# A change to a kernel

A Trainium2 kernel in raw Bass. Each change is traced through the code before it is run; then its result is given, and at the end why.

## The inputs

From the reference program:

~~~python
kernel_name = 'mk_xattn_ffn_d4_seqx_r4_e49ff5'
~~~

The reference program's inputs, by name, type and shape:

~~~text
x: float32 [8, 256, 256]
ctx_2048: float32 [8, 256, 512]
mask_BxS2_if0: int32 [8, 256]
mask_BxS2_fk1: float32 [8, 256]
L0_xattn_W_in: float32 [256, 256]
L0_xattn_b_in: float32 [256]
L0_xattn_g_res: float32 [256]
L0_xattn_g_init: float32 [512]
L0_ffn_g_info: float32 [12, 2, 256]
L0_ffn_W_qkv: float32 [256, 768]
L0_ffn_W_proj: float32 [256, 256]
L0_ffn_b_proj: float32 [256]
L1_xattn_w_qkv: float32 [768, 256]
L1_xattn_w_proj: float32 [256, 256]
L1_xattn_b_proj: float32 [256]
L1_ffn_router_w: float32 [8, 256]
L1_ffn_w1: float32 [256, 3072]
L1_ffn_w2: float32 [3072, 256]
L2_xattn_Wq: float32 [256, 1024]
L2_xattn_Wkv: float32 [512, 2048]
L2_xattn_null_kv: float32 [2, 64]
L2_xattn_Wout: float32 [1024, 256]
L2_xattn_ln_scale: float32 [256]
L2_xattn_ln_bias: float32 [256]
L2_ffn_k0: bool [512, 1024]
L2_ffn_k1: bool [1024, 1024]
L2_ffn_k2: bool [1024, 256]
L2_ffn_s0: float32 []
L2_ffn_s1: float32 []
L2_ffn_s2: float32 []
L3_xattn_W_src: float32 [512, 512]
L3_xattn_b_src: float32 [512]
L3_xattn_W_tgt: float32 [256, 256]
L3_xattn_b_tgt: float32 [256]
L3_xattn_W_out: float32 [256, 512]
L3_xattn_b_out: float32 [256]
L3_ffn_in_proj_w: float32 [768, 256]
L3_ffn_in_proj_b: float32 [768]
L3_ffn_out_proj_w: float32 [256, 256]
L3_ffn_out_proj_b: float32 [256]
L3_ffn_ln1_g: float32 [256]
L3_ffn_ln1_b: float32 [256]
L3_ffn_ln2_g: float32 [256]
L3_ffn_ln2_b: float32 [256]
L3_ffn_wg: float32 [256, 8]
L3_ffn_w1: float32 [8, 256, 1024]
L3_ffn_b1: float32 [8, 1024]
L3_ffn_w2: float32 [8, 1024, 256]
L3_ffn_b2: float32 [8, 256]
~~~

## The kernel

This version passes the check below. Parts that the changes do not touch are left out, as marked.

~~~python
from contextlib import ExitStack
import math
import numpy as np
import concourse.bass as bass
from concourse import mybir
STAGES = 8
F32 = mybir.dt.float32
BF16 = mybir.dt.bfloat16
I32 = mybir.dt.int32
U32 = mybir.dt.uint32
U8 = mybir.dt.uint8
ALU = mybir.AluOpType
ACT = mybir.ActivationFunctionType
AX = mybir.AxisListType
ds = bass.ds
B, N, D = 8, 256, 256
T = B * N
P = 128
KD = D // P
GT = 512
NG = T // GT
# ... lines 22 to 28 left out
def shape_constants():
# ... lines 30 to 32 left out
    parts["ident"] = (p == f)
# ... lines 34 to 47 left out
    parts["iota8"] = np.broadcast_to(np.arange(8)[None, :], (P, 8))
# ... lines 49 to 54 left out
CONST_AT, _ = shape_constants()
CONST_COLS = sum(n for _, n in CONST_AT.values())
class Program:
    pass
def feature_rows(w):
    return w.rearrange("(k p) m -> p k m", p=P)
def build(nc, A, out):
    top = ExitStack()
    with top:
        g = Program()
        g.nc, g.A = nc, A
        def sb(name, shape, dt=F32, ctx=top):
            return ctx.enter_context(nc.sbuf_tensor(name, shape, dt))
        g.used = []
        def sem(name):
            s = nc.alloc_semaphore(name=name)
            g.used.append(s)
            return s
# ... lines 73 to 76 left out
        g.sb, g.sem = sb, sem
        g.bank = [top.enter_context(nc.psum_tensor(f"bank{i}", [P, 512], F32)) for i in range(8)]
        g.X = sb("X", [P, KD, T])
        g.XN = sb("XN", [P, KD, T])
# ... lines 81 to 84 left out
        g.ln_cent = sb("ln_cent", [P, 2, KD, GT])
        g.ln_sq = sb("ln_sq", [P, 2, KD, GT])
        g.ln_std = sb("ln_std", [P, 2, 4])
        g.ln_rstd = sb("ln_rstd", [P, 2, 4])
        g.ln_rm = sb("ln_rm", [P, 2, 3, 4])
        g.hold = sb("hold", [P, 1])
        g.pool_hold = sb("pool_hold", [P, 1])
        g.onesb = sb("onesb", [P, P], BF16)
        start_phase(g)
        if STAGES >= 1:
            depool_layer(g)
            end_layer()
        if STAGES >= 2:
            register_attention_layer(g)
            end_layer()
        if STAGES >= 3:
# ... lines 101 to 107 stand in the diff
            null_attention_layer(g)
            end_layer()
        if STAGES >= 6:
            layer_norm_phase(g, "n2f")
            sign_ffn_layer(g)
            end_layer()
        if STAGES >= 7:
            masked_attention_layer(g)
            end_layer()
        if STAGES >= 8:
            position_attention_layer(g)
            end_layer()
        store_phase(g, out)
def hold_pool(g, po):
    return po.tensor_tensor(g.pool_hold[:], g.eps5[:], g.eps6[:], ALU.add)
def start_phase(g):
    nc = g.nc
    loaded = g.sem("start_loaded")
    g.made = made = nc.alloc_semaphore(name="start_made")
    with nc.Block() as block:
        @block.sync
        def _(sp):
            sp.dma_start(g.cst[:], g.A["const"]).then_inc(loaded, 16)
            sp.dma_start(g.X[:], feature_rows(g.A["x"])).then_inc(loaded, 16)
            sp.wait_ge(loaded, 32)
        @block.vector
        def _(v):
            v.memset(g.eps5[:], EPS).then_inc(made, 1)
            v.memset(g.eps6[:], 1e-6).then_inc(made, 1)
            v.memset(g.onesb[:], 1.0).then_inc(made, 1)
def store_phase(g, out):
    nc = g.nc
    stored = g.sem("stored")
    with nc.Block() as block:
        @block.sync
        def _(sp):
            sp.dma_start(feature_rows(out), g.X[:]).then_inc(stored, 16)
            sp.wait_ge(stored, 16)
def layer_norm_phase(g, tag, src=None, dst=None, gain=None, shift=None, resid=None, rms_gain=None, eps=None,
                     prefetch=None, prepare=None, by_position=False):
    nc = g.nc
    src = g.X if src is None else src
    dst = g.XN if dst is None else dst
    eps = g.eps5 if eps is None else eps
    ident, mean = g.c("ident"), g.c("mean")
    names = ["mean_ready", "centred", "squared", "var_ready", "std_ready", "rstd_ready", "spread", "normed"]
    S = Program()
    (S.mean_ready, S.centred, S.squared, S.var_ready, S.std_ready, S.rstd_ready, S.spread, S.normed) = (
        g.sem(f"{tag}_{n}") for n in names)
    rm = g.sem(f"{tag}_rms_step")
    rmstd = g.sem(f"{tag}_rms_std")
    written = g.sem(f"{tag}_written")
    with nc.Block() as block:
        if prefetch is not None:
            @block.sync
            def _(sp):
                prefetch(sp)
        if prepare is not None:
            @block.gpsimd
            def _(po):
                prepare(po)
        @block.tensor
        def _(pe):
            with pe.Fori(0, NG // 2) as pair:
                gi = 2 * pair
                for j in range(2):
                    for k in range(KD):
                        mm = pe.matmul(g.bank[j][:], mean, src[:, k, ds((gi + j) * GT, GT)],
                                       start=(k == 0), stop=(k == KD - 1))
                    mm.then_inc(S.mean_ready, 1)
                for j in range(2):
                    pe.wait_ge(S.squared, gi + j + 1)
# ... lines 180 to 184 left out
                for j in range(2):
# ... lines 186 to 189 left out
                    mm.then_inc(S.spread, 1)
        @block.scalar
        def _(act):
            with act.Fori(0, NG // 2) as pair:
                gi = 2 * pair
                for j in range(2):
                    act.wait_ge(S.centred, gi + j + 1)
                    act.activation(g.ln_sq[:, j], g.ln_cent[:, j], ACT.Square).then_inc(S.squared, 1)
# ... lines 198 to 206 left out
        def _(v):
            with v.Fori(0, NG // 2) as pair:
# ... lines 209 to 214 left out
                for j in range(2):
                    v.wait_ge(S.std_ready, gi + j + 1)
                    if rms_gain is None:
                        v.reciprocal(g.ln_rstd[:, j], g.ln_std[:, j]).then_inc(S.rstd_ready, 1)
                    else:
                        v.reciprocal(g.ln_std[:, j], g.ln_std[:, j]).then_inc(rm, 1)
# ... lines 221 to 226 left out
                        v.reciprocal(g.ln_rm[:, j, 1], g.ln_rm[:, j, 1]).then_inc(S.normed, 1)
# ... lines 228 to 231 left out
                for j in range(2):
                    v.wait_ge(S.spread, gi + j + 1)
                    for k in range(KD):
# ... lines 235 to 246 left out
                        else:
                            done = v.scalar_tensor_tensor(g.ln_sq[:, j, k], g.ln_cent[:, j, k], gain[:, k:k + 1],
                                                          g.bank[4 + j][:], ALU.mult, ALU.mult)
                            done.then_inc(S.normed, 1)
# ... lines 251 to 258 left out
def depool_layer(g):
    nc, A = g.nc, g.A
    ident, iota, chan = g.c("ident"), g.c("iota"), g.c("chan")
    with ExitStack() as ctx:
        sb = lambda n, s, dt=F32: g.sb("dp_" + n, s, dt, ctx)
# ... lines 264 to 278 left out
        loaded, s1, tr, ct, cp = (g.sem("dp_" + n) for n in ("loaded", "step", "turned", "hits", "plugs"))
        with nc.Block() as block:
            @block.sync
            def _(sp):
                sp.dma_start(lens[:], A["mask_BxS2_if0"]).then_inc(loaded, 16)
                sp.dma_start(W[:], feature_rows(A["L0_xattn_W_in"])).then_inc(loaded, 16)
                sp.dma_start(bias[:], A["L0_xattn_b_in_col"]).then_inc(loaded, 16)
                sp.dma_start(gres[:], A["L0_xattn_g_res_col"]).then_inc(loaded, 16)
                sp.dma_start(ginit[:], A["L0_xattn_g_init"][0:D].unsqueeze(0).to_broadcast([P, D])).then_inc(loaded, 16)
                sp.wait_ge(loaded, 80)
            @block.tensor
            def _(pe):
                pe.wait_ge(s1, 6)
                for c in range(2):
                    mm = pe.transpose(g.bank[0][:, c * B:(c + 1) * B], ends[:, c * P:(c + 1) * P], ident[0:B, 0:B])
                mm.then_inc(tr, 1)
                with pe.Fori(0, B) as b:
                    pe.wait_ge(ct, 2 * b + 2)
                    for c in range(2):
                        mm = pe.matmul(g.bank[1][:, 0:N], g.onesb[:], hit[:, c], start=(c == 0), stop=(c == 1))
                    mm.then_inc(tr, 1)
            @block.vector
            def _(v):
# ... lines 302 to 305 left out
                v.tensor_tensor_scan(ends[:], lensf[:], zeros[0:B], 0.0, ALU.add, ALU.add).then_inc(s1, 1)
                v.wait_ge(s1, 3)
                v.tensor_scalar(ends[:], ends[:], -1.0, None, ALU.add).then_inc(s1, 1)
# ... lines 309 to 311 left out
                v.tensor_tensor(ends[:], ends[:], wrap[:], ALU.add).then_inc(s1, 1)
# ... lines 313 to 315 left out
                with v.Fori(0, B) as b:
                    v.tensor_copy(col[:].unsqueeze(2), endsT[:, :, ds(b, 1)]).then_inc(cp, 1)
                    v.wait_ge(cp, 4 * b + 1)
                    for c in range(2):
                        v.tensor_scalar(hit[:, c], iota, col[:, c:c + 1], None, ALU.is_equal).then_inc(ct, 1)
                    v.wait_ge(tr, b + 2)
                    v.tensor_scalar(bnd[:], g.bank[1][:, 0:N], 1.0, None, ALU.min).then_inc(cp, 1)
                    v.wait_ge(cp, 4 * b + 2)
                    v.tensor_tensor_scan(count[:], bnd[:], zeros[:], 0.0, ALU.add, ALU.add).then_inc(cp, 1)
                    v.wait_ge(cp, 4 * b + 3)
                    v.tensor_scalar(plug[:, ds(b * N, N)], count[:], -1.0, 0.0, ALU.add, ALU.max).then_inc(cp, 1)
                    v.wait_ge(cp, 4 * b + 4)
# ... lines 328 to 336 left out
        ld = [g.sem(f"dq_loaded{j}") for j in range(2)]
        aged, dec, sums, std, rec, us, mm2, done = (g.sem("dq_" + n) for n in (
            "aged", "decayed", "sums", "std", "rec", "patches", "out_ready", "group_done"))
        with nc.Block() as block:
            @block.sync
            def _(sp):
                def load(gi, j):
                    sp.dma_start(cx[:, j], A["ctx_tok"][ds(gi * GT, GT), :].rearrange("(t p) d -> p t d", p=P))\
                      .then_inc(ld[j], 16)
                load(0, 0)
                load(1, 1)
                with sp.Fori(0, NG // 2 - 1) as pair:
                    gi = 2 * pair
                    for j in range(2):
                        sp.wait_ge(done, gi + j + 1)
                        load(gi + j + 2, j)
            @block.scalar
            def _(act):
                with act.Fori(0, NG // 2) as pair:
                    g0 = 2 * pair
                    for j in range(2):
# ... lines 358 to 362 left out
                        act.activation(rs[:], ss[:], ACT.Sqrt, scale=1.0 / DC, bias=g.eps5[:]).then_inc(std, 1)
                        act.wait_ge(aged, 4 * gi + 4)
                        act.activation(gd[:], age[:], ACT.Exp, scale=-DT, bias=0.0).then_inc(dec, 1)
                        act.wait_ge(done, gi + 1)
            @block.vector
            def _(v):
                with v.Fori(0, NG // 2) as pair:
                    g0 = 2 * pair
                    for j in range(2):
                        gi = g0 + j
                        pl = plug[:, ds(gi * GT, GT)]
                        for c in range(2):
                            v.tensor_scalar(age[:, c], pl, chan[:, 2 + c:3 + c], 0.0, ALU.add, ALU.max).then_inc(aged, 1)
# ... lines 376 to 378 left out
                        v.reciprocal(rs[:], rs[:]).then_inc(rec, 1)
# ... lines 380 to 390 left out
                        o.then_inc(done, 1)
                        v.wait_ge(done, gi + 1)
            @block.tensor
            def _(pe):
                with pe.Fori(0, NG) as gi:
# ... lines 396 to 406 left out
                    pe.wait_ge(done, gi + 1)
def attention_stream(g, ctx, tag, heads, dh, groups, keys, front, front_at, q_of, k_of, v_of, slot_of, project, finish,
                     wl, n_weights, mask=None, own_keys=False, load=None, n_loads=0, load_after=None, null=None, reg=None):
    nc = g.nc
    ident = g.c("ident")
# ... lines 412 to 424 left out
    sb = lambda n, s, dt=F32: g.sb(f"{tag}_{n}", s, dt, ctx)
# ... lines 426 to 431 left out
    spreadS = sb("spread", [P, 2, 512])
    outT = sb("outT", [P, OC, N])
    (scored, maxed, exped, turned, copied_v, copied_a, ready, freed_v, freed_a, valued, inverted, widened, scaled) = (
        g.sem(f"{tag}_{n}") for n in ("scored", "maxed", "exped", "turned", "copied_by_vector", "copied_by_scalar",
                                      "shared_ready", "freed_by_vector", "freed_by_scalar", "valued", "inverted",
                                      "widened", "scaled"))
    ld = [g.sem(f"{tag}_loaded{j}") for j in range(2)] if n_loads else None
    S = [g.bank[u] for u in range(4)]
# ... lines 440 to 443 left out
    if null is not None:
# ... lines 445 to 448 left out
        null_taken, null_scaled = g.sem(tag + "_null_taken"), g.sem(tag + "_null_scaled")
    if reg is not None:
        RN = 16 * REG
        rq0 = sb("rq0", [P, KD, REG])
        rq = sb("rq", [P, KD, 16, REG])
        rp = sb("rp", [RN, N])
# ... lines 455 to 497 left out
    def wait_front(eng, b):
        for who in "va":
            taken = [("front", b, k) for k in range(len(front)) if front[k][0] == who]
# ... lines 501 to 505 left out
    with nc.Block() as block:
        @block.sync
        def _(sp):
            if n_loads:
                for b in range(B):
                    if b >= 2:
                        load_after(sp, b - 2, ready, ready_at, valued, R)
                    for d in load(sp, b):
                        d.then_inc(ld[b % 2], 16)
            sp.wait_ge(wl, 16 * n_weights)
# ... lines 516 to 529 left out
        def _(pe):
# ... lines 531 to 552 left out
            def turn(n, f):
                fill = FILLS * n + f
                last = f if NB == 4 else 2 * f + 1
                pe.wait_ge(exped, 4 * n + last + 1)
                if fill >= 2:
                    pe.wait_ge(copied_v if f % 2 == 0 else copied_a, (fill - 2) // 2 + 1)
                for j in range(4):
                    u, blk = (f, j) if NB == 4 else (2 * f + j // 2, j % 2)
                    c0 = (blk // KC) * keys + (blk % KC) * P
                    mm = pe.transpose(TB[f % 2][:, j * P:(j + 1) * P], prob[:, n % 2, u, c0:c0 + P], ident)
                mm.then_inc(turned, 1)
# ... lines 564 to 586 left out
            def shared(use):
# ... lines 588 to 596 left out
                elif use[0] == "spread":
# ... lines 598 to 600 left out
                    for m in range(2):
                        for i in range(2):
                            mm = pe.matmul(bank[:, m * N + i * P:m * N + (i + 1) * P],
                                           wide[:, f % 2, i, m * hc:(m + 1) * hc].rearrange("p h d -> p (h d)"),
                                           ident, start=True, stop=True)
# ... lines 606 to 741 left out
        def _(v):
            v.wait_ge(wl, 16 * n_weights)
            def maxima(n, u):
                v.wait_ge(scored, 4 * n + u + 1)
                v.tensor_reduce(nmax[:, n % 2, u], S[u][:, 0:W].rearrange("p (h k) -> p h k", h=per),
                                AX.X, ALU.max, negate=True).then_inc(maxed, 1)
            def copy_turned(n, f):
                v.wait_ge(turned, FILLS * n + f + 1)
                o = pT[:, n // 2 % 2, 4 * f:4 * f + 4, n % 2] if GA == 4 else pT[:, n % 2, :, f]
                v.tensor_copy(o, TB[f % 2][:].rearrange("p (j q) -> p j q", j=4)).then_inc(copied_v, 1)
            def invert(f):
                v.wait_ge(exped, 4 * RF * (f + 1))
                v.reciprocal(inv[:, f % 2], sums[:, f % 2]).then_inc(inverted, 1)
# ... lines 755 to 766 left out
            def scale(f):
                b, fb = divmod(f, FB)
                v.wait_ge(valued, RF // VR * (f + 1))
                wait_freed(v, ("spread", f))
                v.tensor_tensor(outT[:, 2 * fb:2 * fb + 2].rearrange("p m q -> p (m q)"), O[:], spreadS[:, f % 2],
                                ALU.mult).then_inc(scaled, 1)
                if reg is not None:
                    wait_freed(v, ("reg", b, 3))
                    v.wait_ge(scaled, 2 * f + 1)
                    v.tensor_tensor(outT[:, :, 0:REG], outT[:, :, 0:REG], rout[:], ALU.add).then_inc(scaled, 1)
            def reg_queries(b):
                wait_front(v, b)
                v.tensor_tensor(rq0[:], reg["q"](0, b), reg["q"](1, b), ALU.add).then_inc(reg_made, 1)
# ... lines 780 to 784 left out
            def shared(use):
                bank = shared_bank(use)
                if use[0] == "reg" and use[2] == 0:
                    v.wait_ge(ready, ready_at[use])
                    v.tensor_reduce(rst[:, 0:1], bank[0:RN, 0:N], AX.X, ALU.max, negate=True).then_inc(reg_maxed, 1)
# ... lines 790 to 806 left out
                if use[0] == "reg" and use[2] == 1:
                    v.wait_ge(freed_a, freed_at[("reg", use[1], 0)])
                    v.reciprocal(rst[:, 2:3], rst[:, 1:2]).then_inc(reg_inverted, 1)
# ... lines 810 to 843 left out
def register_attention_layer(g):
    nc, A = g.nc, g.A
    with ExitStack() as ctx:
        sb = lambda n, s, dt=F32: g.sb("ra_" + n, s, dt, ctx)
# ... lines 848 to 850 left out
        wl, wp = g.sem("rs_weights"), g.sem("ra_weights")
        qm = sb("qm", [P, T], BF16)
        km = sb("km", [P, B, 2, N], BF16)
        with ExitStack() as inner:
            ib = lambda n, s, dt=F32: g.sb("rs_" + n, s, dt, inner)
            info = ib("info", [P, KD])
            def prefetch(sp):
                sp.dma_start(Wqkv[:], feature_rows(A["L0_ffn_W_qkv"])).then_inc(wl, 16)
                sp.dma_start(info[:], A["L0_info_col"]).then_inc(wl, 16)
                sp.dma_start(Wp[:], feature_rows(A["L0_ffn_W_proj"])).then_inc(wp, 16)
                sp.dma_start(bias[:], A["L0_ffn_b_proj_col"]).then_inc(wp, 16)
# ... lines 862 to 875 left out
            ga, gb, qp, qc, q2s, dt, ns, rs, rt, mn, smp, fin, sent = (g.sem("rs_" + n) for n in (
                "info_step", "info_product", "q_product", "q_copied", "q_squared", "dots", "norms", "inverse",
                "ratio", "mean_product", "sim_copied", "class_step", "rows_sent"))
            with nc.Block() as block:
                @block.sync
                def _(sp):
                    sp.wait_ge(fin, 15)
                    for r in [32 * quad + c for quad in range(4) for c in range(2)]:
                        sp.dma_start(qm[r:r + 1, :], rows[:, r % 32].rearrange("p b n -> p (b n)")).then_inc(sent, 16)
                        sp.dma_start(km[r:r + 1], krows[:, r % 32]).then_inc(sent, 16)
                    sp.wait_ge(sent, 16 * 16)
# ... lines 887 to 913 left out
                def _(act):
                    act.wait_ge(gb, 1)
                    act.activation(gn[:, 0:1], g.bank[7][0:16, 0:1], ACT.Sqrt).then_inc(ga, 1)
                    with act.Fori(0, NG) as gi:
                        act.wait_ge(qc, gi + 1)
                        for m in range(KD):
                            a = act.activation(q2[:, m], q[:, m], ACT.Square)
                        a.then_inc(q2s, 1)
                        act.wait_ge(dt, 2 * gi + 2)
                        act.activation(nr[:], g.bank[3][0:16, :], ACT.Sqrt).then_inc(ns, 1)
                        act.wait_ge(smp, gi + 1)
                @block.vector
                def _(v):
# ... lines 927 to 933 left out
                    v.reciprocal(gn[:, 1:2], gn[:, 0:1]).then_inc(ga, 1)
                    v.wait_ge(ga, 6)
                    with v.Fori(0, NG) as gi:
# ... lines 937 to 941 left out
                        v.reciprocal(nr[:], nr[:]).then_inc(rs, 1)
# ... lines 943 to 957 left out
                    v.reciprocal(span[:], span[:]).then_inc(fin, 1)
# ... lines 959 to 966 left out
                    v.tensor_scalar(rows[:, 1], pos[:], -1.0, 1.0, ALU.mult, ALU.add).then_inc(fin, 1)
# ... lines 968 to 979 left out
        made, cleared = g.sem("ra_made"), g.sem("ra_cleared")
        with nc.Block() as block:
            @block.vector
            def _(v):
                v.memset(rmask[:], 1.0).then_inc(made, 1)
                v.wait_ge(made, 1)
                v.memset(rmask[0:1], 0.0).then_inc(made, 1)
            @block.gpsimd
            def _(po):
                po.memset(vz[:], 0.0).then_inc(cleared, 1)
# ... lines 990 to 1016 left out
def add_to_stream(g, bias):
    def finish(v, bank, b):
        for m in range(KD):
            x = g.X[:, m, b * N:(b + 1) * N]
            f = v.scalar_tensor_tensor(x, bank[:, m * N:(m + 1) * N], bias[:, m:m + 1], x, ALU.add, ALU.add)
        return f
    return finish
def qkv_front(g, Wqkv, qz, even, keys_of, values_of, plain_values_of=None):
    def two_chunks(first):
        def product(pe, bank, b):
            for m in range(KD):
                for k in range(KD):
                    mm = pe.matmul(bank[:, m * N:(m + 1) * N], Wqkv[:, k, (first + m) * P:(first + m + 1) * P],
                                   g.XN[:, k, b * N:(b + 1) * N], start=(k == 0), stop=(k == KD - 1))
# ... lines 1031 to 1036 left out
    def take_keys(act, bank, b):
        return act.activation(keys_of(b), bank[:].rearrange("p (m n) -> p m n", m=KD), ACT.Copy)
    def value_product(pe, bank, b):
        for t in range(2):
            for k in range(KD):
                mm = pe.matmul(bank[:, t * D:(t + 1) * D], g.XN[:, k, b * N + t * P:b * N + (t + 1) * P],
# ... lines 1043 to 1055 left out
def context_attention_layer(g):
    nc, A = g.nc, g.A
    with ExitStack() as ctx:
        sb = lambda n, s, dt=F32: g.sb("ca_" + n, s, dt, ctx)
# ... lines 1060 to 1065 left out
        wl, zeroed = g.sem("ca_weights"), g.sem("ca_zeroed")
        def prefetch(sp):
            sp.dma_start(Wqkv[:], feature_rows(A["L1_xattn_w_qkv"])).then_inc(wl, 16)
            sp.dma_start(Wp[:], feature_rows(A["L1_xattn_w_proj"])).then_inc(wl, 16)
            sp.dma_start(bias[:], A["L1_xattn_b_proj_col"]).then_inc(wl, 16)
# ... lines 1071 to 1074 left out
        layer_norm_phase(g, "n1x", prefetch=prefetch, prepare=prepare)
        def load(sp, b):
            yield sp.dma_start(kk[:, b % 2, :, 0:N], feature_rows(A["ctx"][0:D, b * N:(b + 1) * N]))
            yield sp.dma_start(vv[:, b % 2, 0:2],
                               A["ctx_values"][b * N:(b + 1) * N, :].rearrange("(t p) d -> p t d", p=P))
        def load_after(sp, b, ready, ready_at, valued, R):
            sp.wait_ge(valued, R // 2 * (b + 1))
        front = qkv_front(g, Wqkv, qz, g.c("even16"), lambda b: kk[:, b % 2, :, N:2 * N], lambda b: vv[:, b % 2, 2:4])
        def q_of(h, i, b):
            s = 32 * ((h % 8) // 2)
            return qz[s:s + 32, b % 2, h % 2, h // 8, i * P:(i + 1) * P]
        def k_of(h, i, b):
            s = 32 * ((h % 8) // 2)
            return kk[s:s + 32, b % 2, h // 8, :]
        groups = [[[8 * m + 2 * a + odd] for a in range(4)] for m in range(2) for odd in range(2)]
        attention_stream(g, ctx, "ca", 16, 16, groups, 2 * N, front, (0, 4, 6), q_of, k_of,
                         lambda h, c, b: vv[:, b % 2, c, 32 * h:32 * h + 32], pair_slot,
                         project(Wp, KD), add_to_stream(g, bias), wl, 3, load=load, n_loads=2, load_after=load_after)
# ... lines 1093 to 1238 stand in the diff
    INNER = H * DH
    IC = INNER // P
    with ExitStack() as outer:
        gain = g.sb("na_gain", [P, KD], F32, outer)
        shift = g.sb("na_shift", [P, KD], F32, outer)
        with ExitStack() as ctx:
            sb = lambda n, s, dt=F32: g.sb("na_" + n, s, dt, ctx)
            Wq = sb("Wq", [P, KD, INNER])
            Wkv = sb("Wkv", [P, KC, 2 * INNER])
            Wo = sb("Wo", [P, IC, D])
            cxT = sb("cxT", [P, 2, KC, N])
            qq = sb("q", [P, 2, IC, N])
            kk = sb("k", [P, 2, IC, N + 1])
            vv = sb("v", [P, 2, 2, INNER])
            nv = sb("nv", [P, IC, H])
            nk = sb("nk", [P, IC])
            wl, nkl, placed = g.sem("na_weights"), g.sem("na_null_loaded"), g.sem("na_null_placed")
            def prefetch(sp):
                for half in range(2):
                    sp.dma_start(nk[half * DH:(half + 1) * DH, :], A["L2_null_key"]).then_inc(nkl, 16)
                sp.dma_start(Wq[:], feature_rows(A["L2_xattn_Wq"])).then_inc(wl, 16)
                sp.dma_start(Wkv[:], feature_rows(A["L2_xattn_Wkv"])).then_inc(wl, 16)
                sp.dma_start(Wo[:], feature_rows(A["L2_xattn_Wout"])).then_inc(wl, 16)
                sp.dma_start(nv[:].rearrange("p k h -> p (k h)"), A["L2_null_values"]).then_inc(wl, 16)
                sp.dma_start(gain[:], A["L2_xattn_ln_scale_col"]).then_inc(wl, 16)
                sp.dma_start(shift[:], A["L2_xattn_ln_bias_col"]).then_inc(wl, 16)
# ... lines 1265 to 1269 left out
            layer_norm_phase(g, "n2x", prefetch=prefetch, prepare=prepare)
            def load(sp, b):
                yield sp.dma_start(cxT[:, b % 2], feature_rows(A["ctx"][:, b * N:(b + 1) * N]))
            front = []
            for m0 in range(0, IC, 2):
                def q_product(pe, bank, b, m0=m0):
                    for m in range(2):
                        for k in range(KD):
                            mm = pe.matmul(bank[:, m * N:(m + 1) * N], Wq[:, k, (m0 + m) * P:(m0 + m + 1) * P],
                                           g.XN[:, k, b * N:(b + 1) * N], start=(k == 0), stop=(k == KD - 1))
# ... lines 1280 to 1289 left out
                def k_take(eng, bank, b, m0=m0):
                    return eng.activation(kk[:, b % 2, m0:m0 + 2, 0:N], bank[:].rearrange("p (m n) -> p m n", m=2),
                                          ACT.Copy)
# ... lines 1293 to 1306 left out
            def finish(v, bank, b):
                return v.tensor_copy(g.XN[:, :, b * N:(b + 1) * N], bank[:].rearrange("p (m n) -> p m n", m=KD))
# ... lines 1309 to 1325 left out
def sign_ffn_layer(g):
    nc, A = g.nc, g.A
    F1, F2 = 1024, 1024
    C1, C2 = F1 // P, F2 // P
    with ExitStack() as ctx:
        sb = lambda n, s, dt=F32: g.sb("sf_" + n, s, dt, ctx)
        W0 = sb("W0", [P, KD, F1], BF16)
        W1 = sb("W1", [P, C1, F2], BF16)
        W2 = sb("W2", [P, C2, D], BF16)
        sc = sb("sc", [P, 3])
        with ExitStack() as inner:
# ... lines 1337 to 1341 left out
            wl, st = g.sem("sk_loaded"), g.sem("sk_step")
            with nc.Block() as block:
                @block.sync
                def _(sp):
                    sp.dma_start(k0[:], feature_rows(A["L2_ffn_k0"])).then_inc(wl, 16)
                    sp.dma_start(k1[:], feature_rows(A["L2_ffn_k1"])).then_inc(wl, 16)
                    sp.dma_start(k2[:], feature_rows(A["L2_ffn_k2"])).then_inc(wl, 16)
                    for n in range(3):
                        sp.dma_start(sc[:, n:n + 1], A[f"L2_ffn_s{n}"].unsqueeze(0).to_broadcast([P, 1])).then_inc(wl, 16)
                    sp.wait_ge(wl, 96)
                @block.vector
                def _(v):
                    v.wait_ge(wl, 96)
                    b0 = k0[:].bitcast(U8)
                    v.tensor_tensor(dif[:], b0[:, 0:KD], b0[:, KD:2 * KD], ALU.subtract).then_inc(st, 1)
                    v.wait_ge(st, 1)
                    v.tensor_scalar(W0[:], dif[:], 2.0, None, ALU.mult).then_inc(st, 1)
                    v.tensor_scalar(W1[:], k1[:].bitcast(U8), 2.0, -1.0, ALU.mult, ALU.add).then_inc(st, 1)
                    v.tensor_scalar(W2[:], k2[:].bitcast(U8), 2.0, -1.0, ALU.mult, ALU.add).then_inc(st, 1)
                    v.tensor_scalar(sc[:, 0:2], sc[:, 0:2], 2.0, None, ALU.mult).then_inc(st, 1)
# ... lines 1362 to 1366 left out
        xc, st, sp0, hp, ha, s1, hs, y, done = (g.sem("sf_" + n) for n in (
            "group_copied", "x_split", "x_parts", "hidden", "relu", "h_split", "h_parts", "output", "group_done"))
        CT = C1 + C2
        with nc.Block() as block:
            @block.gpsimd
            def _(po):
                with po.Fori(0, NG) as gi:
                    po.tensor_copy(xf[:], g.XN[:, :, ds(gi * GT, GT)]).then_inc(xc, 1)
                    po.wait_ge(done, gi + 1)
            @block.tensor
            def _(pe):
                with pe.Fori(0, NG) as gi:
                    pe.wait_ge(sp0, gi + 1)
                    for c in range(CT):
# ... lines 1381 to 1395 left out
                        mm.then_inc(hp, 1)
# ... lines 1397 to 1403 left out
                    pe.wait_ge(done, gi + 1)
            @block.scalar
            def _(act):
                with act.Fori(0, NG) as gi:
                    for c in range(CT):
                        act.wait_ge(hp, CT * gi + c + 1)
                        if c >= 4:
                            act.wait_ge(hs, CT * gi + c - 3)
                        n = 0 if c < C1 else 1
                        act.activation(hf[:, c % 4], g.bank[c % 4][:], ACT.Relu, scale=sc[:, n:n + 1]).then_inc(ha, 1)
                    act.wait_ge(done, gi + 1)
            @block.vector
            def _(v):
                with v.Fori(0, NG) as gi:
                    v.wait_ge(xc, gi + 1)
# ... lines 1419 to 1427 left out
                    f.then_inc(done, 1)
                    v.wait_ge(done, gi + 1)
def masked_attention_layer(g):
    nc, A = g.nc, g.A
    H, DH = 8, 32
    with ExitStack() as ctx:
        sb = lambda n, s, dt=F32: g.sb("ma_" + n, s, dt, ctx)
# ... lines 1435 to 1449 left out
        wl, ml, st = g.sem("ma_weights"), g.sem("mk_loaded"), g.sem("mk_step")
        def prefetch(sp):
            m1 = A["mask_BxS2_fk1"].rearrange("b n -> (b n)")
            sp.dma_start(mrow[:], m1.unsqueeze(0).to_broadcast([P, T])).then_inc(ml, 16)
            sp.dma_start(mcol[:], A["mask_col"]).then_inc(ml, 16)
            for t, name in ((Ws, "L3_xattn_W_src"), (Wt, "L3_xattn_W_tgt"), (Wo, "L3_xattn_W_out")):
                sp.dma_start(t[:], feature_rows(A[name])).then_inc(wl, 16)
            sp.dma_start(bs[:], A["L3_xattn_b_src_col"]).then_inc(wl, 16)
            sp.dma_start(bt[:], A["L3_xattn_b_tgt_col"]).then_inc(wl, 16)
            sp.dma_start(bo[:], A["L3_xattn_b_out_col"]).then_inc(wl, 16)
            sp.dma_start(bv[:], A["L3_xattn_b_src"][D:2 * D].unsqueeze(0)).then_inc(wl, 16)
        def prepare(po):
            po.wait_ge(ml, 32)
            po.tensor_scalar(drop[:], mrow[:], 0.0, -BIG, ALU.is_equal, ALU.mult).then_inc(st, 1)
# ... lines 1464 to 1497 left out
        def v_take(act, bank, b):
            for t in range(2):
                o = act.activation(vv[:, b % 3, t], bank[:, t * D:(t + 1) * D], ACT.Copy,
                                   scale=mcol[:, 2 * b + t:2 * b + t + 1])
# ... lines 1502 to 1521 left out
def position_attention_layer(g):
    nc, A = g.nc, g.A
    H, DH, NP = 4, 64, 16
    with ExitStack() as outer:
# ... lines 1526 to 1528 left out
        with ExitStack() as ctx:
# ... lines 1530 to 1540 left out
            wl, made = g.sem("pa_weights"), g.sem("pa_made")
            def prefetch(sp):
                sp.dma_start(W[:], feature_rows(A["L3_ffn_in_proj_w"])).then_inc(wl, 16)
                sp.dma_start(Wo[:], feature_rows(A["L3_ffn_out_proj_w"])).then_inc(wl, 16)
                sp.dma_start(bi[:], A["L3_ffn_in_proj_b_col"]).then_inc(wl, 16)
                sp.dma_start(bo[:], A["L3_ffn_out_proj_b_col"]).then_inc(wl, 16)
                sp.dma_start(bv[:], A["L3_ffn_in_proj_b"][2 * D:3 * D].unsqueeze(0)).then_inc(wl, 16)
                sp.dma_start(gain[:], A["L3_ffn_ln1_g_col"]).then_inc(wl, 16)
                sp.dma_start(shift[:], A["L3_ffn_ln1_b_col"]).then_inc(wl, 16)
# ... lines 1550 to 1606 left out
        expert_layer(g, lambda prefetch, prepare: layer_norm_phase(g, "npa", src=Y, dst=g.XN, gain=gain, shift=shift,
                                                                   prefetch=prefetch, prepare=prepare))
def expert_layer(g, norm):
    nc, A = g.nc, g.A
    E, FF = 8, 1024
    CAP = T // E
    FC = FF // P
    TT = T // P
    ident = g.c("ident")
    with ExitStack() as outer:
# ... lines 1617 to 1620 left out
        with ExitStack() as ctx:
# ... lines 1622 to 1667 left out
            def prefetch(sp):
                sp.dma_start(Wg[:], feature_rows(A["L3_ffn_wg"])).then_inc(wl, 16)
                sp.dma_start(gain[:], A["L3_ffn_ln2_g_col"]).then_inc(wl, 16)
                sp.dma_start(shift[:], A["L3_ffn_ln2_b_col"]).then_inc(wl, 16)
                load_weights(sp, 0)
                load_weights(sp, 1)
                sp.wait_ge(zeroed, 1)
                for n in range(T // (4 * P)):
                    sp.dma_start(sent[n * 4 * P:(n + 1) * 4 * P, :].rearrange("(t p) d -> p t d", p=P), zero[:])\
                      .then_inc(zs, 16)
# ... lines 1678 to 1680 left out
                po.tensor_scalar(rev8[:], g.c("iota8"), -1.0, float(E), ALU.mult, ALU.add).then_inc(made, 1)
# ... lines 1682 to 1686 left out
            with nc.Block() as block:
# ... lines 1688 to 1804 left out
                def _(v):
                    spread = lambda t: t[:].unsqueeze(2).to_broadcast([P, TT, E])
# ... lines 1807 to 1917 left out
    A = {k: nc.dram_tensor("in_" + k, v.shape, _mybir.dt.from_np(v.dtype), kind="ExternalInput").ap()
         for k, v in lay.items()}
# ... lines 1920 to 1923 left out
~~~

## The check

Each version is built for the chip and then run in the instruction-level simulator with its race detector on. The run must end, and the outputs must be finite and agree with the reference within bounds. A version can fail by a data race, a semaphore race, a deadlock, NaN or inf, wrong values, a read of memory that it has not written, or a refusal by the build. The simulator fills memory that was never written with NaN and refuses most reads of bytes that still belong to an earlier tile.

## Change 1, to the kernel above

~~~diff
--- before.py
+++ after.py
@@ -101,7 +101,6 @@
             context_attention_layer(g)
             end_layer()
         if STAGES >= 4:
-            layer_norm_phase(g, "n1f")
             routed_ffn_layer(g)
             end_layer()
         if STAGES >= 5:
@@ -1093,146 +1092,203 @@
 def routed_ffn_layer(g):
     nc, A = g.nc, g.A
     E, WIDTHS = 8, [256] * 4 + [512] * 4
+    first_col = [sum(WIDTHS[:e]) for e in range(E)]
     TW = sum(WIDTHS)
     CH = TW // P
-    RS = 28
-    expert = [e for e, w in enumerate(WIDTHS) for _ in range(w // P)]
+    NI = NG * E
     ident = g.c("ident")
+    def chunks(i):
+        gi, e = divmod(i, E)
+        return range(CH * gi + first_col[e] // P, CH * gi + (first_col[e] + WIDTHS[e]) // P)
+    item_of = [i for i in range(NI) for _ in chunks(i)]
     with ExitStack() as ctx:
         sb = lambda n, s, dt=F32: g.sb("rf_" + n, s, dt, ctx)
         W1 = sb("W1", [P, KD, TW])
         W2 = sb("W2", [P, CH, D])
         Wr = sb("Wr", [P, KD, E])
-        xg = sb("xg", [P, KD, GT])
         ex = sb("ex", [P, 4, E])
         pr = sb("pr", [P, 4, E])
         top = sb("top", [P, 4, 8])
         idx = sb("idx", [P, 4, 8], U32)
         idf = sb("idf", [P, 4, 8])
         den = sb("den", [P, 4])
-        comb = sb("comb", [P, 4, E])
-        comb2 = sb("comb2", [P, 4, E])
-        cw = sb("cw", [P, E, GT])
+        won = sb("won", [P, 2, 4, E])
+        comb = sb("comb", [P, 2, 4, E])
         r = sb("r", [P, 3, GT])
-        rc = sb("rc", [P, 3, GT])
-        hh = sb("hh", [P, 3, GT])
-        wl, xc, rp, ee, rv, cp, cc, hp, ra, rcd, hd, y, done = (g.sem("rf_" + n) for n in (
-            "weights", "group_copied", "logits", "exp", "route_step", "spread", "spread_copied", "hidden", "relu",
-            "weighted", "squared", "output", "group_done"))
+        h = sb("h", [P, 8, GT])
+        acc = sb("acc", [P, 2, 4, D])
+        router, chosen = g.sem("rf_router_loaded"), g.sem("rf_route_step")
+        weights = [g.sem(f"rf_weights{e}") for e in range(E)]
+        logits, taken, h_ready, relu, squared, y_ready, mixed, turned, added = (g.sem("rf_" + n) for n in (
+            "logits_ready", "logits_taken", "hidden_ready", "relu", "squared", "output_ready", "mixed", "turned", "added"))
+        def prefetch(sp):
+            sp.dma_start(Wr[:], feature_rows(A["L1_ffn_router_w"])).then_inc(router, 16)
+            for e in range(E):
+                c = slice(first_col[e], first_col[e] + WIDTHS[e])
+                sp.dma_start(W1[:, :, c], feature_rows(A["L1_ffn_w1"])[:, :, c]).then_inc(weights[e], 16)
+                k = slice(first_col[e] // P, (first_col[e] + WIDTHS[e]) // P)
+                sp.dma_start(W2[:, k], feature_rows(A["L1_ffn_w2"])[:, k]).then_inc(weights[e], 16)
+        layer_norm_phase(g, "n1f", prefetch=prefetch)
+        BR = g.bank[3]
+        STEPS = 22
+        def output(i, t):
+            return g.bank[4 + 2 * (i % 2) + t // 2][:, (t % 2) * D:(t % 2 + 1) * D]
         with nc.Block() as block:
             @block.sync
             def _(sp):
-                sp.dma_start(Wr[:], feature_rows(A["L1_ffn_router_w"])).then_inc(wl, 16)
-                sp.dma_start(W1[:], feature_rows(A["L1_ffn_w1"])).then_inc(wl, 16)
-                sp.dma_start(W2[:], feature_rows(A["L1_ffn_w2"])).then_inc(wl, 16)
-                sp.wait_ge(wl, 48)
-            @block.gpsimd
-            def _(po):
-                with po.Fori(0, NG) as gi:
-                    po.tensor_copy(xg[:], g.XN[:, :, ds(gi * GT, GT)]).then_inc(xc, 1)
-                    for c in range(CH):
-                        po.wait_ge(ra, CH * gi + c + 1)
-                        if c == 0:
-                            po.wait_ge(cc, E * gi + E)
-                        if c >= 3:
-                            po.wait_ge(hd, CH * gi + c - 2)
-                        po.tensor_tensor(rc[:, c % 3], r[:, c % 3], cw[:, expert[c]], ALU.mult).then_inc(rcd, 1)
-                        po.wait_ge(rcd, CH * gi + c + 1)
-                    po.wait_ge(done, gi + 1)
+                sp.wait_ge(router, 16)
+                for e in range(E):
+                    sp.wait_ge(weights[e], 32)
             @block.tensor
             def _(pe):
-                pe.wait_ge(wl, 48)
-                with pe.Fori(0, NG) as gi:
-                    pe.wait_ge(xc, gi + 1)
+                def route(gi):
+                    if gi >= 2:
+                        pe.wait_ge(added, KD * (gi - 1))
+                    elif gi == 1:
+                        pe.wait_ge(taken, 1)
                     for t in range(4):
                         for k in range(KD):
-                            mm = pe.matmul(g.bank[0][:, t * E:(t + 1) * E], xg[:, k, t * P:(t + 1) * P], Wr[:, k],
-                                           start=(k == 0), stop=(k == KD - 1))
-                    mm.then_inc(rp, 1)
-                    pe.wait_ge(rv, RS * gi + RS)
-                    for e in range(E):
-                        if e >= 2:
-                            pe.wait_ge(cc, E * gi + e - 1)
-                        for t in range(4):
-                            mm = pe.matmul(g.bank[e % 2][:, t * P:(t + 1) * P],
-                                           comb[:, t, e:e + 1].to_broadcast([P, P]), ident, start=True, stop=True)
-                        mm.then_inc(cp, 1)
-                    def out(c):
-                        pe.wait_ge(hd, CH * gi + c + 1)
-                        for m in range(KD):
-                            mm = pe.matmul(g.bank[6 + m][:], W2[:, c, m * P:(m + 1) * P], hh[:, c % 3],
-                                           start=(c == 0), stop=(c == CH - 1), skip_group_check=True)
-                        mm.then_inc(y, 1)
-                    for c in range(CH):
-                        if c >= 3:
-                            pe.wait_ge(ra, CH * gi + c - 2)
+                            mm = pe.matmul(BR[:, t * E:(t + 1) * E], g.XN[:, k, gi * GT + t * P:gi * GT + (t + 1) * P],
+                                           Wr[:, k], start=(k == 0), stop=(k == KD - 1))
+                    mm.then_inc(logits, 1)
+                def hidden(i):
+                    gi, e = divmod(i, E)
+                    if gi == 0:
+                        pe.wait_ge(weights[e], 32)
+                    for n in chunks(i):
+                        if n >= 3:
+                            pe.wait_ge(relu, n - 2)
+                        c = n % CH
                         for k in range(KD):
-                            mm = pe.matmul(g.bank[2 + c % 3][:], W1[:, k, c * P:(c + 1) * P], xg[:, k],
-                                           start=(k == 0), stop=(k == KD - 1))
-                        mm.then_inc(hp, 1)
-                        if c >= 2:
-                            out(c - 2)
-                    out(CH - 2)
-                    out(CH - 1)
-                    pe.wait_ge(done, gi + 1)
+                            mm = pe.matmul(g.bank[n % 3][:], W1[:, k, c * P:(c + 1) * P],
+                                           g.XN[:, k, gi * GT:(gi + 1) * GT], start=(k == 0), stop=(k == KD - 1))
+                        mm.then_inc(h_ready, 1)
+                def out(i):
+                    own = chunks(i)
+                    pe.wait_ge(squared, own[-1] + 1)
+                    for t in range(4):
+                        if i >= 2:
+                            pe.wait_ge(mixed, 4 * (i - 2) + t // 2 * 2 + 2)
+                        for n in own:
+                            mm = pe.matmul(output(i, t), h[:, n % 8, t * P:(t + 1) * P], W2[:, n % CH],
+                                           start=(n == own[0]), stop=(n == own[-1]), skip_group_check=True)
+                        mm.then_inc(y_ready, 1)
+                def turn(gi, m):
+                    pe.wait_ge(mixed, 4 * E * (gi + 1))
+                    if m == 1:
+                        pe.wait_ge(added, KD * gi + 1)
+                    else:
+                        pe.wait_ge(taken, min(gi + 2, NG))
+                    for t in range(4):
+                        mm = pe.transpose(BR[:, t * P:(t + 1) * P], acc[:, gi % 2, t, m * P:(m + 1) * P], ident)
+                    mm.then_inc(turned, 1)
+                pe.wait_ge(router, 16)
+                route(0)
+                hidden(0)
+                for i in range(NI):
+                    if i + 1 < NI:
+                        hidden(i + 1)
+                    out(i)
+                    gi, e = divmod(i, E)
+                    if e == 3 and gi + 1 < NG:
+                        route(gi + 1)
+                    if gi > 0 and e < KD:
+                        turn(gi - 1, e)
+                for m in range(KD):
+                    turn(NG - 1, m)
             @block.scalar
             def _(act):
-                with act.Fori(0, NG) as gi:
-                    act.wait_ge(rp, gi + 1)
-                    act.activation(ex[:].rearrange("p t e -> p (t e)"), g.bank[0][:, 0:4 * E], ACT.Exp, scale=-1.0)\
-                       .then_inc(ee, 1)
-                    for e in range(E):
-                        act.wait_ge(cp, E * gi + e + 1)
-                        act.activation(cw[:, e], g.bank[e % 2][:], ACT.Copy).then_inc(cc, 1)
-                    for c in range(CH):
-                        act.wait_ge(hp, CH * gi + c + 1)
-                        if c >= 3:
-                            act.wait_ge(hd, CH * gi + c - 2)
-                        act.activation(r[:, c % 3], g.bank[2 + c % 3][:], ACT.Relu).then_inc(ra, 1)
-                    act.wait_ge(done, gi + 1)
+                def take(gi):
+                    act.wait_ge(logits, gi + 1)
+                    if gi > 0:
+                        act.wait_ge(chosen, STEPS * (gi - 1) + 2)
+                    act.activation(ex[:].rearrange("p t e -> p (t e)"), BR[:, 0:4 * E], ACT.Exp, scale=-1.0)\
+                       .then_inc(taken, 1)
+                def rectify(i):
+                    for n in chunks(i):
+                        act.wait_ge(h_ready, n + 1)
+                        if n >= 3:
+                            act.wait_ge(squared, n - 2)
+                        act.activation(r[:, n % 3], g.bank[n % 3][:], ACT.Relu).then_inc(relu, 1)
+                take(0)
+                rectify(0)
+                for i in range(NI):
+                    if i + 1 < NI:
+                        rectify(i + 1)
+                    gi, e = divmod(i, E)
+                    if e == 3 and gi + 1 < NG:
+                        take(gi + 1)
             @block.vector
             def _(v):
-                with v.Fori(0, NG) as gi:
-                    v.wait_ge(ee, gi + 1)
-                    v.tensor_scalar(ex[:], ex[:], 1.0, None, ALU.add).then_inc(rv, 1)
-                    v.wait_ge(rv, RS * gi + 1)
-                    v.reciprocal(pr[:], ex[:]).then_inc(rv, 1)
-                    v.wait_ge(rv, RS * gi + 2)
+                def choose(gi):
+                    base = STEPS * gi
+                    v.wait_ge(taken, gi + 1)
+                    v.tensor_scalar(ex[:], ex[:], 1.0, None, ALU.add).then_inc(chosen, 1)
+                    v.wait_ge(chosen, base + 1)
+                    v.reciprocal(pr[:], ex[:]).then_inc(chosen, 1)
+                    v.wait_ge(chosen, base + 2)
+                    v.memset(g.hold[:], 0.0)
                     for t in range(4):
-                        v.memset(g.hold[:], 0.0)
-                        v.max(top[:, t], pr[:, t]).then_inc(rv, 1)
-                        v.wait_ge(rv, RS * gi + 2 + 2 * t + 1)
-                        v.memset(g.hold[:], 0.0)
-                        v.max_index(idx[:, t], top[:, t], pr[:, t]).then_inc(rv, 1)
-                        v.wait_ge(rv, RS * gi + 2 + 2 * t + 2)
-                    v.tensor_copy(idf[:], idx[:]).then_inc(rv, 1)
-                    v.tensor_tensor(den[:], top[:, :, 0], top[:, :, 1], ALU.add).then_inc(rv, 1)
-                    v.wait_ge(rv, RS * gi + 12)
-                    v.tensor_scalar(den[:], den[:], 1e-20, None, ALU.add).then_inc(rv, 1)
-                    v.wait_ge(rv, RS * gi + 13)
-                    v.reciprocal(den[:], den[:]).then_inc(rv, 1)
-                    v.wait_ge(rv, RS * gi + 14)
+                        v.max(top[:, t], pr[:, t]).then_inc(chosen, 1)
+                    v.wait_ge(chosen, base + 6)
+                    v.memset(g.hold[:], 0.0)
+                    for t in range(4):
+                        v.max_index(idx[:, t], top[:, t], pr[:, t]).then_inc(chosen, 1)
+                    v.tensor_tensor(den[:], top[:, :, 0], top[:, :, 1], ALU.add).then_inc(chosen, 1)
+                    v.wait_ge(chosen, base + 10)
+                    v.tensor_copy(idf[:], idx[:]).then_inc(chosen, 1)
+                    v.wait_ge(chosen, base + 11)
+                    v.tensor_scalar(den[:], den[:], 1e-20, None, ALU.add).then_inc(chosen, 1)
                     for n in range(2):
-                        v.tensor_tensor(top[:, :, n], top[:, :, n], den[:], ALU.mult).then_inc(rv, 1)
-                    v.wait_ge(rv, RS * gi + 16)
+                        v.tensor_tensor(won[:, n], g.c("iota8").unsqueeze(1).to_broadcast([P, 4, E]),
+                                        idf[:, :, n:n + 1].to_broadcast([P, 4, E]), ALU.is_equal).then_inc(chosen, 1)
+                    v.wait_ge(chosen, base + 12)
+                    v.reciprocal(den[:], den[:]).then_inc(chosen, 1)
+                    v.wait_ge(chosen, base + 15)
+                    for n in range(2):
+                        v.tensor_tensor(top[:, :, n], top[:, :, n], den[:], ALU.mult).then_inc(chosen, 1)
+                    for n in range(2):
+                        v.wait_ge(chosen, base + 16 + n)
+                        v.tensor_tensor(won[:, n], won[:, n], top[:, :, n:n + 1].to_broadcast([P, 4, E]), ALU.mult)\
+                         .then_inc(chosen, 1)
+                    v.wait_ge(chosen, base + 19)
+                    v.tensor_tensor(comb[:, gi % 2], won[:, 0], won[:, 1], ALU.add).then_inc(chosen, 3)
+                def square(i):
+                    for n in chunks(i):
+                        v.wait_ge(relu, n + 1)
+                        if n >= 8:
+                            v.wait_ge(y_ready, 4 * item_of[n - 8] + 4)
+                        v.tensor_tensor(h[:, n % 8], r[:, n % 3], r[:, n % 3], ALU.mult).then_inc(squared, 1)
+                def mix(i):
+                    gi, e = divmod(i, E)
+                    if e == 0:
+                        v.wait_ge(chosen, STEPS * (gi + 1))
                     for t in range(4):
-                        v.tensor_scalar(comb[:, t], g.c("iota8"), idf[:, t, 0:1], top[:, t, 0:1],
-                                        ALU.is_equal, ALU.mult).then_inc(rv, 1)
-                        v.tensor_scalar(comb2[:, t], g.c("iota8"), idf[:, t, 1:2], top[:, t, 1:2],
-                                        ALU.is_equal, ALU.mult).then_inc(rv, 1)
-                        v.wait_ge(rv, RS * gi + 16 + 3 * t + 2)
-                        v.tensor_tensor(comb[:, t], comb[:, t], comb2[:, t], ALU.add).then_inc(rv, 1)
-                    for c in range(CH):
-                        v.wait_ge(rcd, CH * gi + c + 1)
-                        if c >= 3:
-                            v.wait_ge(y, CH * gi + c - 2)
-                        v.tensor_tensor(hh[:, c % 3], rc[:, c % 3], r[:, c % 3], ALU.mult).then_inc(hd, 1)
-                    v.wait_ge(y, CH * gi + CH)
-                    for m in range(KD):
-                        x = g.X[:, m, ds(gi * GT, GT)]
-                        f = v.tensor_tensor(x, g.bank[6 + m][:], x, ALU.add)
-                    f.then_inc(done, 1)
-                    v.wait_ge(done, gi + 1)
+                        v.wait_ge(y_ready, 4 * i + t + 1)
+                        o, c = acc[:, gi % 2, t], comb[:, gi % 2, t, e:e + 1]
+                        if e == 0:
+                            v.tensor_scalar(o, output(i, t), c, None, ALU.mult).then_inc(mixed, 1)
+                        else:
+                            v.wait_ge(mixed, 4 * (i - 1) + t + 1)
+                            v.scalar_tensor_tensor(o, output(i, t), c, o, ALU.mult, ALU.add).then_inc(mixed, 1)
+                def add(gi, m):
+                    v.wait_ge(turned, KD * gi + m + 1)
+                    x = g.X[:, m, gi * GT:(gi + 1) * GT]
+                    v.tensor_tensor(x, BR[:], x, ALU.add).then_inc(added, 1)
+                square(0)
+                choose(0)
+                for i in range(NI):
+                    if i + 1 < NI:
+                        square(i + 1)
+                    mix(i)
+                    gi, e = divmod(i, E)
+                    if e == 5 and gi + 1 < NG:
+                        choose(gi + 1)
+                    if gi > 0 and e < KD:
+                        add(gi - 1, e)
+                for m in range(KD):
+                    add(NG - 1, m)
+                v.wait_ge(added, KD * NG)
 def null_attention_layer(g):
     nc, A = g.nc, g.A
     H, DH = 16, 64
~~~

### Trace

1. Hunks in order.
 - The first hunk drops the outer `layer_norm_phase(g, "n1f")`.
 - The second rewrites `routed_ffn_layer`. It drops `xg`, `comb2`, `cw`, `rc`, `hh` and the gpsimd block.
 - It adds `won`, a two-slot `comb`, an eight-slot `h` and `acc` [P,2,4,D].
 - Weights load per expert on `weights[e]` in a prefetch inside the norm phase, and the router loads on `router`.
 - PE uses bank 3 (`BR`) for logits and turns, banks 0-2 for hidden, and banks 4-7 for outputs through `output(i, t)`.
 - ACT has `take` and `rectify`. DVE has `choose` (`STEPS = 22`), `square`, `mix` and `add`. Beside `router` and `weights[e]`, the new semaphores are `logits`, `taken`, `chosen`, `h_ready`, `relu`, `squared`, `y_ready`, `mixed`, `turned` and `added`.

2. Is the normalization still done? `layer_norm_phase(g, "n1f", prefetch=prefetch)` stands before the new block with the same tag and default operands, so XN is produced once. Its prefetch fills Wr, W1 and W2, which only the later block reads.

3. Space. Removed per partition: xg 4096, cw 16384, rc 6144, hh 6144, comb and comb2 256, together 33024 bytes. Added: h 16384, acc 8192, won 256, comb 256, together 25088. The layer shrinks, so space closes.

4. Weight loads. Each `weights[e]` receives 16 + 16 and is waited at 32, the full amount of both DMAs. `hidden(i)` waits on it for gi = 0, and SP waits for all of them. W2 for expert e is read in `out(i)`, after `hidden(i)`. This closes.

5. Hidden path. For i = 0, chunks are 0 and 1; for i = 4 they are 8 to 11; for i = 8 (gi = 1) they are 24 and 25. Writing bank n % 3 waits for `relu` n - 2, which covers chunk n - 3. ACT writing r[n % 3] waits for `squared` n - 2, also chunk n - 3. `h` slot n % 8 waits for `y_ready` of the item holding n - 8: n = 8 waits for 4, item 0 finished. `out(0)` needs `squared` 2, and DVE runs `square(0)` before anything else. The ring is sound.

6. Could the order of work deadlock? DVE does `square(i+1)` and then `mix(i)`. PE does `hidden(i+1)` and then `out(i)`. For i = 7, `square(8)` needs chunks 24 and 25, whose h slots were last used by 16 and 17 (item 6); `out(6)` precedes `hidden(8)` on PE. `route(1)` follows `out(3)` and waits for `taken` 1. `choose(1)`, after `mix(5)`, waits for `taken` 2. For gi = 2, `route` waits for `added` 2, given by `add(0, 1)` in trip 9 before PE's trip 11. No cycle appears.

7. Now `choose` with gi = 0, counting `chosen`. Add 1.0 gives 1 and reciprocal 2. Four `v.max` give 3 to 6. Four `v.max_index` give 7 to 10. The `den` sum, which carries `.then_inc(chosen, 1)`, gives 11. The `idf` copy gives 12, `den` + 1e-20 gives 13, the two `won` comparisons 14 and 15, and the `den` reciprocal 16. The two `top` products give 17 and 18, the two `won` products 19 and 20. The last, `then_inc(chosen, 3)`, gives 23. `STEPS` is 22.

8. Does each wait cover its producer?
 - `base + 6` covers the maxima, and `base + 10` covers the indices.
 - `base + 11` covers the `den` sum but not the `idf` copy, which is 12. The `won` comparisons then read `idf` with no wait on 12.
 - `base + 12` stands before `v.reciprocal(den[:], den[:])`, but its input is written by increment 13.
 - `base + 15` stands before the `top` products, but the reciprocal is 16.
 - `base + 16 + n` should be 17 + n.
 - `base + 19` should be 20.
 Each is one short.

9. Does the engine's own queue order these? VectorE is FIFO for issue, but the Trainium skill's Vector engine page says the DRAIN does not make a same-engine read-after-write safe: a [P,1] statistic was read stale without a semaphore. It also says that one intervening op removes this effect. Two comparisons stand between `den` + 1e-20 and its reciprocal, so that pair might give right values. The `den` reciprocal and the first `top` product are adjacent, and wait 15 can be met while the reciprocal is in flight. No semaphore orders them.

10. Second group, gi = 1: base is 22 while `chosen` already stands at 23. `v.wait_ge(chosen, base + 1)` is then met before the add of this group finishes, and `v.reciprocal(pr[:], ex[:])` follows it directly. For gi = 2, base is 44 against a true 46, so the shortfall grows. `mix` at gi = 0 waits for 22, met only by the final increment. At gi = 2 it waits for 66, which is reached by 46 + 20, before `comb` is written. ACT's `take(2)` waits for 24, met by the gi = 1 add rather than its reciprocal, so the write to `ex` is unordered with that read as well.

11. Output banks. `output(0, 0)` is bank 4 columns 0-255 and `output(0, 1)` is bank 4 columns 256-511. PE increments `y_ready` after each t. `mix` waits for `4 * i + t + 1`, so for t = 0 it reads bank 4 at count 1 while PE may be writing t = 1 into the same bank and all four quadrants. The Trainium skill's PSUM page calls this a collision even for disjoint columns. The reuse side rounds to whole banks (`t // 2 * 2 + 2`); the read side does not. In trip 0 `mix(0)` follows `choose(0)` and may come late, but later trips have no such delay. This is an unordered bank access as well.

12. `BR` otherwise. `turn(gi-1, 0)` waits for `taken` gi + 1, `turn(.., 1)` for `added`, and `route` for `added` from gi = 2 on, `route(1)` for `taken` 1. All `BR` readers are covered. Logit groups close one by one within the bank, so accumulation is sound. The final increment of 3 on a vector instruction is unusual; the skill speaks of compute increments of 1, which leaves a small chance of a refusal.

13. Weighing. The off-by-one waits in `choose` leave same-engine reads of `idf`, `den`, `top` and `won` unordered from the first group, on every schedule. The early `mix` read of a half-written bank is a second unordered pair. Both are data races and should be met before wrong values matter. The forecast is a data race, first at the `won` or `den` reads in `choose(0)`.

Verdict before the run: it fails with a data race (chance of passing: 5 in 100).

### Result

The version failed with a data race.

~~~text
RaceCondition: Single-core race (core 0)
READ(rf_idf) without proper synchronization with prior op WRITE(rf_idf) which is DVE instruction #1040, but this READ is only synchronized with DVE instructions through #1039.
Prior Instruction I-10474 : DVE TensorCopy wait:S[rf_route_step]>=10 out=[dt.float32@rf_idf_set:[[32, 128], [1, 32]]] in=[dt.uint32@rf_idx_set:[[32, 128], [1, 32]]]  update:S[rf_route_step]++1
Current Instruction I-10477 : DVE TensorTensor out=[dt.float32@rf_won_set:[[64, 128], [1, 32]]] in=[dt.float32@cst_set+1324:[[1348, 128], [0, 4], [1, 8]], dt.float32@rf_idf_set:[[32, 128], [8, 4], [0, 8]]] op=AluOpType.is_equal  update:S[rf_route_step]++1
~~~

## Trying a fix

Steps 7 and 8 found this: I-10474 is the `idf` copy, increment 12; I-10477 is a `won` comparison behind wait 11, hence #1039 against #1040. The waits and `STEPS` need the true counts, the last being 21. Step 11's half-bank read is mended likewise.

~~~diff
--- before.py
+++ after.py
@@ -1131,5 +1131,5 @@
         layer_norm_phase(g, "n1f", prefetch=prefetch)
         BR = g.bank[3]
-        STEPS = 22
+        STEPS = 21
         def output(i, t):
             return g.bank[4 + 2 * (i % 2) + t // 2][:, (t % 2) * D:(t % 2 + 1) * D]
@@ -1236,22 +1236,22 @@
                         v.max_index(idx[:, t], top[:, t], pr[:, t]).then_inc(chosen, 1)
                     v.tensor_tensor(den[:], top[:, :, 0], top[:, :, 1], ALU.add).then_inc(chosen, 1)
-                    v.wait_ge(chosen, base + 10)
+                    v.wait_ge(chosen, base + 11)
                     v.tensor_copy(idf[:], idx[:]).then_inc(chosen, 1)
-                    v.wait_ge(chosen, base + 11)
+                    v.wait_ge(chosen, base + 12)
                     v.tensor_scalar(den[:], den[:], 1e-20, None, ALU.add).then_inc(chosen, 1)
                     for n in range(2):
                         v.tensor_tensor(won[:, n], g.c("iota8").unsqueeze(1).to_broadcast([P, 4, E]),
                                         idf[:, :, n:n + 1].to_broadcast([P, 4, E]), ALU.is_equal).then_inc(chosen, 1)
-                    v.wait_ge(chosen, base + 12)
+                    v.wait_ge(chosen, base + 15)
                     v.reciprocal(den[:], den[:]).then_inc(chosen, 1)
-                    v.wait_ge(chosen, base + 15)
+                    v.wait_ge(chosen, base + 16)
                     for n in range(2):
                         v.tensor_tensor(top[:, :, n], top[:, :, n], den[:], ALU.mult).then_inc(chosen, 1)
+                    v.wait_ge(chosen, base + 18)
                     for n in range(2):
-                        v.wait_ge(chosen, base + 16 + n)
                         v.tensor_tensor(won[:, n], won[:, n], top[:, :, n:n + 1].to_broadcast([P, 4, E]), ALU.mult)\
                          .then_inc(chosen, 1)
-                    v.wait_ge(chosen, base + 19)
-                    v.tensor_tensor(comb[:, gi % 2], won[:, 0], won[:, 1], ALU.add).then_inc(chosen, 3)
+                    v.wait_ge(chosen, base + 20)
+                    v.tensor_tensor(comb[:, gi % 2], won[:, 0], won[:, 1], ALU.add).then_inc(chosen, 1)
                 def square(i):
                     for n in chunks(i):
@@ -1265,5 +1265,5 @@
                         v.wait_ge(chosen, STEPS * (gi + 1))
                     for t in range(4):
-                        v.wait_ge(y_ready, 4 * i + t + 1)
+                        v.wait_ge(y_ready, 4 * i + t // 2 * 2 + 2)
                         o, c = acc[:, gi % 2, t], comb[:, gi % 2, t, e:e + 1]
                         if e == 0:
~~~

Each dependent read in `choose` now waits for its producer, and 20 increments plus one make `STEPS` 21, so `take` and `mix` count correctly in every group. `mix` waits for both halves of a bank; PE writes the second half without needing that `mix`, so no cycle arises. No tile grows. The remaining risk is a later fault hidden by the first, perhaps in `BR` or the left-out code; it looks small. Chance of passing: 88 in 100.

The patched version passed the check.

The run confirms that `choose` is ordered and that 20 + 1 agrees with `STEPS = 21`; the patched version was not run on a chip. The patch cures the fault. The `y_ready` hunk rests on step 11 and the code, since no run tested it alone. It gives up the overlap of `mix` on a bank's first half with PE writing the second. Wait 11 counts one and wait 15 two more than their readers need; wait 18 counts one more than the first `won` product needs and is exact for the second.

## Why change 1 failed

The rule that the check applies is that a same-engine read on VectorE needs an explicit drain between or a wait that covers its producer. The Vector engine page of the Trainium skill gives the ground: the DRAIN alone does not make such a read safe, though one op between removed the stale read in what was measured. Before the change, waits 12, 13, 14 and 16 counted every producer, and 16 + 12 matched `RS = 28`. With one op between, harm on a chip from the reported pair alone is unsettled; the last `won` product and the sum are adjacent, so a stale read there is likely.

The trace in hindsight. The forecast before the change's run was right, and steps 7 and 8 decided it.

Step 11 is false in one clause: "later trips have no such delay". `choose(gi + 1)` runs after `mix` when `e == 5`, so `mix(6)`, `mix(14)` and `mix(22)` also follow a `choose`. Its finding stands from the code: the failing `mix` could read half a bank while PE wrote the other half. The message does not show it. In the patched version `mix` waits for `4 * i + t // 2 * 2 + 2`, so both halves are written before the read.

Step 12's doubt about a refusal of `then_inc(chosen, 3)` is settled: the build accepted it. The drift in step 10 is sound arithmetic, but no run reached a report of it. Its last clause, that the write to `ex` in `take(2)` is unordered with the read, is false. `take(2)` also waits for `logits` 3, and `route(2)` gives that only after `added` 2, which `add(0, 1)` gives on VectorE after `choose(1)`, so the write is ordered after the reciprocal's read of `ex`.

To carry over. When a hand-numbered semaphore chain is rewritten on one engine, list every increment in issue order and compare each wait, and the per-group step, with the number of the producer it must cover. When two outputs share a PSUM bank and a 32-partition quadrant, check that no matmul can write either of them while another engine reads there.
